# A change to a kernel

A Trainium2 kernel in raw Bass. Each change is traced through the code before it is run; then its result is given, and at the end why.

## The inputs

The reference program's inputs, by name, type and shape:

~~~text
L0_attn_X: float32 [4, 1024, 128]
L0_attn_Wq: float32 [128, 128]
L0_attn_bq: float32 [128]
L0_attn_Wk: float32 [128, 128]
L0_attn_bk: float32 [128]
L0_attn_Wv: float32 [128, 128]
L0_attn_bv: float32 [128]
L0_attn_Wo: float32 [128, 128]
L0_attn_bo: float32 [128]
L0_ffn_Wqkv: float32 [6, 128, 3072]
L0_ffn_q_scale: float32 [6, 64]
L0_ffn_k_scale: float32 [6, 64]
L0_ffn_Wo: float32 [6, 1024, 128]
L0_ffn_ln_g: float32 [6, 128]
L0_ffn_ln_b: float32 [6, 128]
L0_ffn_W1: float32 [6, 128, 682]
L0_ffn_b1: float32 [6, 682]
L0_ffn_W2: float32 [6, 341, 128]
L0_ffn_b2: float32 [6, 128]
L0_c: float32 [4, 128]
L0_wmod: float32 [128, 768]
~~~

## The kernel

This version passes the check below. Parts that the changes do not touch are left out, as marked.

~~~python
from contextlib import ExitStack
import numpy as np
import concourse.bass as bass
from concourse import mybir
F32 = mybir.dt.float32
BF16 = mybir.dt.bfloat16
F32R = mybir.dt.float32r
ALU = mybir.AluOpType
ACT = mybir.ActivationFunctionType
AX = mybir.AxisListType
P = 128
B, S, D = 4, 1024, 128
NT = S // P
H, DH = 16, 8
NL = 6
LH, LD = 16, 64
INNER = LH * LD
WIN = 32
FF = int(D * 4 * 2 / 3)
LN_EPS = 1e-5
MASKED = -1e30
QB = 64
KB = QB + WIN
CH = [(c * P, min(P, FF - c * P)) for c in range((FF + P - 1) // P)]
NPART = 3
NPROD = NPART * NPART * DH
MROW = 96
KROWS = MROW + 2
GH = 4
NG = B * H // GH
VW = 32
class Count:
    def __init__(self, sem, per=1):
        self.sem, self.per = sem, per
    def at(self, n, k=None):
        k = self.per if k is None else k
        if isinstance(n, tuple):
            base, off = n
            return base * self.per + (self.per * off + k)
        return self.per * n + k
    def wait(self, engine, n, k=None):
        engine.wait_ge(self.sem, self.at(n, k))
def build(nc, ins, out):
    pe, act, dve, pool, sp = nc.tensor, nc.scalar, nc.vector, nc.gpsimd, nc.sync
    whole = ExitStack()
    def sb(ctx, name, shape, dt=F32):
        return ctx.enter_context(nc.sbuf_tensor(name, shape, dt))
    def ps(ctx, name, shape, dt=F32):
        return ctx.enter_context(nc.psum_tensor(name, shape, dt))
    def count(ctx, name, per=1):
        return Count(ctx.enter_context(nc.semaphore(name)), per)
    X = sb(whole, "X", [P, B, NT, D])
    ident = sb(whole, "ident", [P, P])
    ident_b = sb(whole, "ident_b", [P, P], BF16)
    ones = sb(whole, "ones", [P, P])
    gate_b = sb(whole, "gate_b", [P, B, D])
    spare = sb(whole, "spare", [P, 1])
    x_mid = nc.dram_tensor("x_mid", [P, B, NT, D], F32, kind="Internal").ap()
    parts_d = [nc.dram_tensor(f"parts_{n}", [B, NPART, P, S], BF16, kind="Internal").ap() for n in "qk"]
    x_dram = ins["X"].rearrange("b (t p) c -> p b t c", p=P)
    out_dram = out.rearrange("b (t p) c -> p b t c", p=P)
    first = ExitStack()
    mod = sb(first, "mod", [P, 6, B, D])
    VA = sb(first, "VA", [P, B, NT, H, DH + 1])
    AO = sb(first, "AO", [P, B, NT, D])
    woT = sb(first, "woT", [P, D])
    rows = sb(first, "rows", [1, 2, D])
    with ExitStack() as c:
        cT = sb(c, "cT", [P, B])
        wmod = sb(c, "wmod", [P, 6 * D])
        sig = sb(c, "sig", [P, 3, B])
        modT = sb(c, "modT", [P, 6, B])
        tmp = sb(c, "tmp", [P, 2, 2, B])
        diag = sb(c, "diag", [P, 6, B, D])
        p_mod = ps(c, "p_mod", [P, 6, B])
        p_bc = ps(c, "p_bc", [P, 6, B, D])
        s_in = count(c, "s_in", 16)
        s_cst = count(c, "s_cst")
        s_v = count(c, "s_v")
        s_e = count(c, "s_e")
        s_m = count(c, "s_m")
        s_dg = count(c, "s_dg")
        s_bc = count(c, "s_bc")
        s_mc = count(c, "s_mc")
        for dst, src in ((cT[:, :], ins["cT"]), (wmod[:, :], ins["wmod"]), (X[:, :, :, :], x_dram),
                         (woT[:, :], ins["woT"]), (rows[:, 0, :], ins["bv"]), (rows[:, 1, :], ins["bo"])):
            sp.dma_start(dst, src).then_inc(s_in.sem, 16)
        pool.memset(ident[:, :], 0.0).then_inc(s_cst.sem, 1)
        pool.memset(ones[:, :], 1.0).then_inc(s_cst.sem, 1)
        pool.memset(VA[:, :, :, :, DH:DH + 1], 1.0).then_inc(s_cst.sem, 1)
        pool.wait_ge(s_cst.sem, 3)
        pool.affine_select(out=ident[:, :], in_=ident[:, :], compare_op=ALU.not_equal, fill=1.0,
                           base=0, pattern=[[-1, P]], channel_multiplier=1).then_inc(s_cst.sem, 1)
        act.wait_ge(s_in.sem, 16 * 6)
        act.activation(sig[:, 0, :], cT[:, :], ACT.Exp, scale=-1.0).then_inc(s_e.sem, 1)
        n_v = 0
        def step(ins_):
            nonlocal n_v
            n_v += 1
            ins_.then_inc(s_v.sem, 1)
            dve.wait_ge(s_v.sem, n_v)
        dve.wait_ge(s_cst.sem, 4)
        step(dve.tensor_copy(ident_b[:, :], ident[:, :]))
        dve.wait_ge(s_e.sem, 1)
        step(dve.tensor_scalar_add(sig[:, 1, :], sig[:, 0, :], 1.0))
        step(dve.reciprocal(sig[:, 2, :], sig[:, 1, :]))
        step(dve.tensor_tensor(out=sig[:, 0, :], in0=cT[:, :], in1=sig[:, 2, :], op=ALU.mult))
        pe.wait_ge(s_v.sem, n_v)
        pe.wait_ge(s_in.sem, 16 * 6)
        for j in range(6):
            mm = pe.matmul(p_mod[:, j, :], wmod[:, j * D:(j + 1) * D], sig[:, 0, :], start=True, stop=True)
        mm.then_inc(s_m.sem, 1)
        dve.wait_ge(s_m.sem, 1)
        step(dve.tensor_copy(modT[:, :, :], p_mod[:, :, :]))
        scales, gates = modT[:, 1:5:3, :], modT[:, 2:6:3, :]
        step(dve.tensor_scalar_add(scales, scales, 1.0))
        step(dve.tensor_scalar(tmp[:, 0, :, :], gates, -1.0, None, ALU.mult))
        step(dve.tensor_tensor(out=tmp[:, 0, :, :], in0=gates, in1=tmp[:, 0, :, :], op=ALU.max))
        step(dve.tensor_scalar_max(tmp[:, 0, :, :], tmp[:, 0, :, :], 0.25))
        step(dve.tensor_scalar(tmp[:, 1, :, :], gates, 0.0, 2.0, ALU.is_ge, ALU.mult))
        step(dve.tensor_scalar_add(tmp[:, 1, :, :], tmp[:, 1, :, :], -1.0))
        step(dve.tensor_tensor(out=gates, in0=tmp[:, 0, :, :], in1=tmp[:, 1, :, :], op=ALU.mult))
        for j in range(6):
            for b in range(B):
                dg = dve.tensor_scalar(diag[:, j, b, :], ident[:, :], modT[:, j, b:b + 1], None, ALU.mult)
            dg.then_inc(s_dg.sem, 1)
            s_dg.wait(pe, j)
            pe.matmul(p_bc[:, j, :, :], ones[:, :], diag[:, j, :, :], start=True, stop=True).then_inc(s_bc.sem, 1)
            s_bc.wait(act, j)
            act.activation(mod[:, j, :, :], p_bc[:, j, :, :], ACT.Copy).then_inc(s_mc.sem, 1)
        dve.wait_ge(s_mc.sem, 6)
        dve.tensor_copy(gate_b[:, :, :], mod[:, 5, :, :])
        nc.all_engine_barrier()
    CT = 4
    NC = B * NT // CT
    with ExitStack() as c:
        wT = [sb(c, f"w{n}T", [P, D]) for n in "qkv"]
        bias = sb(c, "bias_qk", [P, 2])
        stats = sb(c, "stats", [P, 2, CT, 6])
        mv = sb(c, "mv", [P, 2, CT, 2])
        power = sb(c, "power", [P, CT])
# ... lines 142 to 161 left out
        s_pd = [[count(c, f"s_pd{u}{n}", 16) for n in "qk"] for u in range(2)]
        for dst, src in ((wT[0][:, :], ins["wqT"]), (wT[1][:, :], ins["wkT"]), (wT[2][:, :], ins["wvT"]),
                         (bias[:, 0:1], ins["bq"]), (bias[:, 1:2], ins["bk"])):
            sp.dma_start(dst, src).then_inc(s_w.sem, 16)
        pool.memset(power[:, :], -0.5).then_inc(s_pw.sem, 1)
# ... lines 167 to 169 left out
        def layernorm(n, b, u, fresh):
# ... lines 171 to 190 left out
            for m, op in ((1, ALU.mult), (0, ALU.add)):
                s_ln.wait(dve, n, 5 - m)
                dve.tensor_tensor(out=hn[:, u, :, :], in0=hn[:, u, :, :],
                                  in1=mod[:, m, b, :].unsqueeze(1).broadcast_to([P, CT, D]),
                                  op=op).then_inc(s_ln.sem, 1)
        def chunk(n, b, u, fresh, more=True):
# ... lines 197 to 212 left out
                s_va.wait(pe, (n[0], n[1] - 2))
            for j in range(CT):
                pe.matmul(p_v[:, u, j, :], hT[:, u, j * P:(j + 1) * P], wT[2][:, :], start=True, stop=False)
                mm = pe.matmul(p_v[:, u, j, :], ones[0:1, :], rows[:, 0, :], start=False, stop=True)
            mm.then_inc(s_vp.sem, 1)
            for i in range(2):
                s_qk.wait(act, n, i + 1)
                if not fresh:
                    s_sp.wait(act, (n[0], n[1] - 2))
                act.activation(full[:, u, i, :], p_qk[:, u, i, :], ACT.Identity,
                               bias=bias[:, i:i + 1]).then_inc(s_full.sem, 1)
            s_vp.wait(act, n)
            act.activation(VA[:, b, CT * u:CT * u + CT, :, 0:DH],
                           p_v[:, u, :, :].rearrange("p t (h d) -> p t h d", d=DH),
                           ACT.Copy).then_inc(s_va.sem, 1)
            if more:
                layernorm((n[0], n[1] + 1), b + u, 1 - u, fresh and u == 0)
            for i in range(2):
                s_full.wait(dve, n, i + 1)
                if not fresh:
                    s_pd[u][i].wait(dve, (b, -1))
                k = 5 * i
                dve.tensor_copy(parts[:, u, i, 0, :], full[:, u, i, :]).then_inc(s_sp.sem, 1)
                s_sp.wait(dve, n, k + 1)
                dve.tensor_tensor(out=rest[:, i, :], in0=full[:, u, i, :], in1=parts[:, u, i, 0, :],
                                  op=ALU.subtract).then_inc(s_sp.sem, 1)
                s_sp.wait(dve, n, k + 2)
                dve.tensor_copy(parts[:, u, i, 1, :], rest[:, i, :]).then_inc(s_sp.sem, 1)
                s_sp.wait(dve, n, k + 3)
                dve.tensor_tensor(out=parts[:, u, i, 2, :], in0=rest[:, i, :], in1=parts[:, u, i, 1, :],
                                  op=ALU.subtract).then_inc(s_sp.sem, 2)
                s_sp.wait(sp, n, k + 5)
                sp.dma_start(parts_d[i][b, :, :, u * CT * P:(u + 1) * CT * P].rearrange("j p n -> p j n"),
                             parts[:, u, i, :, :]).then_inc(s_pd[u][i].sem, 16)
        layernorm((0, 0), 0, 0, True)
        for u in range(2):
            chunk((0, u), 0, u, True)
        with nc.Fori(1, B - 1) as b:
            for u in range(2):
                chunk((b * 2, u), b, u, False)
        for u in range(2):
            chunk((2 * (B - 1), u), B - 1, u, False, more=(u == 0))
        for u in range(2):
            for i in range(2):
                s_pd[u][i].wait(sp, B - 1)
        nc.all_engine_barrier()
    with ExitStack() as c:
        QA = sb(c, "QA", [KROWS, 2, 2, GH, 512], BF16)
        KA = sb(c, "KA", [KROWS, 2, GH, S], BF16)
        VG = sb(c, "VG", [P, 2, NT, GH, VW])
        E = sb(c, "E", [P, 4, GH, 512])
        negmax = sb(c, "negmax", [P, 2, GH, 4])
        nm = sb(c, "nm", [GH * 4, 2, P])
        nmb = sb(c, "nmb", [GH * 4, 2, 2, P], BF16)
        OE = sb(c, "OE", [P, 2, 512])
        rsum = sb(c, "rsum", [P, 2, 4, GH])
        p_max = ps(c, "p_max", [P, 2, S])
        p_s = ps(c, "p_s", [P, 2, 512])
        p_o = ps(c, "p_o", [P, 2, 512])
        HU = 16
        s_z = count(c, "s_z")
        s_ld = count(c, "s_ld", 16 * 3 * NPART * NPART)
        s_vg = count(c, "s_vg")
        s_mx = count(c, "s_mx", 2 * HU + 2)
        s_mr = count(c, "s_mr", 2 * HU + 2)
        s_mb = count(c, "s_mb", 4)
        s_md = count(c, "s_md", 64)
        s_st = count(c, "s_st", 64)
        s_ex = count(c, "s_ex", 64)
        s_pv = count(c, "s_pv", 16)
        s_oe = count(c, "s_oe", 2)
        s_ot = count(c, "s_ot", 2)
        s_rc = count(c, "s_rc", 2)
        s_ao = count(c, "s_ao", 2)
        pool.memset(QA[:, :, :, :, :], 0.0).then_inc(s_z.sem, 1)
        pool.memset(VG[:, :, :, :, :], 0.0).then_inc(s_z.sem, 1)
        dve.memset(KA[:, :, :, :], 0.0).then_inc(s_z.sem, 1)
        dve.wait_ge(s_z.sem, 3)
        dve.memset(KA[MROW:KROWS, :, :, :], 1.0).then_inc(s_z.sem, 1)
        sp.wait_ge(s_z.sem, 4)
        pool.wait_ge(s_z.sem, 4)
        pe.wait_ge(s_z.sem, 4)
        def add(n, d):
            return (n[0], n[1] + d) if isinstance(n, tuple) else n + d
        def heads(hg):
            return slice(hg * GH, hg * GH + GH) if isinstance(hg, int) else bass.ds(hg * GH, GH)
        def load(n, b, hg, p, reuse):
            if reuse:
                s_st.wait(sp, add(n, -2))
            for i in range(NPART):
                for j in range(NPART):
                    r = (i * NPART + j) * DH
                    q = parts_d[0][b, i].rearrange("(h d) n -> d h n", d=DH)
                    k = parts_d[1][b, j].rearrange("(h d) n -> d h n", d=DH)
                    for qh in range(2):
                        sp.dma_start(QA[r:r + DH, p, qh, :, :], q[:, heads(hg), qh * 512:(qh + 1) * 512])\
                            .then_inc(s_ld.sem, 16)
                    sp.dma_start(KA[r:r + DH, p, :, :], k[:, heads(hg), :]).then_inc(s_ld.sem, 16)
        def values(n, b, hg, p, reuse):
            if reuse:
                s_pv.wait(pool, add(n, -2))
            pool.tensor_copy(VG[:, p, :, :, 0:DH + 1], VA[:, b, :, heads(hg), :]).then_inc(s_vg.sem, 1)
        unit_log = {}
        def max_unit(n, p, qh, i, reuse, halves=(0, 1)):
            k = qh * (HU + 1) + i
            c_, qt = divmod(i, 4)
            if 0 in halves and (reuse or k >= 2):
                s_mr.wait(pe, n if k >= 2 else add(n, -1), k - 1 if k >= 2 else 2 * HU + 2 + k - 1)
            if i == 0 and qh == 0:
                s_ld.wait(pe, n)
            slot = k % 2
            for j in halves:
                mm = pe.matmul(p_max[:, slot, j * 512:(j + 1) * 512], QA[0:NPROD, p, qh, c_, qt * P:(qt + 1) * P],
                               KA[0:NPROD, p, c_, j * 512:(j + 1) * 512], start=True, stop=True)
            if 1 not in halves:
                return
            mm.then_inc(s_mx.sem, 1)
            s_mx.wait(dve, n, k + 1)
            dve.tensor_reduce(negmax[:, qh, c_, qt:qt + 1], p_max[:, slot, :], axis=AX.X, op=ALU.max,
                              negate=True).then_inc(s_mr.sem, 1)
        def max_rows(n, p, qh, reuse):
            k = qh * (HU + 1) + HU
            slot = k % 2
            s_mr.wait(pe, n, k)
            pe.transpose(p_max[0:GH * 4, slot, 0:P], negmax[:, qh, :, :].rearrange("p c q -> p (c q)"),
                         ident[:, :]).then_inc(s_mx.sem, 1)
            s_mx.wait(dve, n, k + 1)
            dve.tensor_copy(nm[:, qh, :], p_max[0:GH * 4, slot, 0:P]).then_inc(s_mr.sem, 1)
            s_mr.wait(dve, n, k + 1)
            if reuse:
# ... lines 343 to 348 left out
            for j in range(2):
                sp.dma_start(QA[MROW + j:MROW + j + 1, p, qh, :, :],
                             nmb[:, qh, j, :]).then_inc(s_md.sem, 16)
        def score(n, p, s, c_, reuse):
# ... lines 353 to 358 left out
            if kb == 0 and c_ == 0:
                s_md.wait(pe, n, 32 * (qh + 1))
            pe.matmul(p_s[:, i % 2, :], KA[:, p, c_, kb * P:(kb + 1) * P], QA[:, p, qh, c_, :],
                      start=True, stop=True).then_inc(s_st.sem, 1)
            s_st.wait(act, n, i + 1)
# ... lines 364 to 367 left out
        def weigh(n, p, s, reuse, halves=(0, 1)):
            qh, kb = divmod(s, 8)
            if kb == 0:
                if 0 not in halves:
                    return
                lo, hi = 0, 512
            else:
                lo, hi = 256 * halves[0], 256 * (halves[-1] + 1)
            s_ex.wait(pe, n, 4 * s + 4)
            if s == 0:
                s_vg.wait(pe, n)
            if kb == 0 and reuse:
                s_ao.wait(pe, add(n, -1), qh + 1)
            for c_ in range(GH):
                mm = pe.matmul(p_o[c_ * VW:(c_ + 1) * VW, qh, lo:hi], VG[:, p, kb, c_, :], E[:, s % 4, c_, lo:hi],
                               start=(kb == 0), stop=(kb == 7), skip_group_check=True)
            if hi == 512:
                mm.then_inc(s_pv.sem, 1)
        def result_copy(n, qh, reuse):
            s_pv.wait(dve, n, 8 * (qh + 1))
            if reuse:
                s_ot.wait(dve, add(n, -1), qh + 1)
            dve.tensor_copy(OE[:, qh, :], p_o[:, qh, :]).then_inc(s_oe.sem, 1)
        def result(n, b, hg, qh, reuse):
# ... lines 392 to 395 left out
            s_ot.wait(dve, n, qh + 1)
            o = p_o[:, qh, :].rearrange("p (q c w) -> p q c w", q=4, w=VW)
            dve.reciprocal(rsum[:, qh, :, :], o[:, :, :, DH]).then_inc(s_rc.sem, 1)
            s_rc.wait(dve, n, qh + 1)
            a = AO[:, b, 4 * qh:4 * qh + 4, :].rearrange("p q (g c d) -> p q g c d", g=H // GH, d=DH)
            a = a[:, :, hg, :, :]
            dve.tensor_tensor(out=a, in0=o[:, :, :, 0:DH],
                              in1=rsum[:, qh, :, :].unsqueeze(3).broadcast_to([P, 4, GH, DH]),
                              op=ALU.mult).then_inc(s_ao.sem, 1)
        def group(n, p, at, nxt, prev, reuse):
            for s in range(16):
# ... lines 407 to 440 left out
                if s == 11:
                    result(n, *at, 0, reuse)
        load(0, 0, 0, 0, False)
        values(0, 0, 0, 0, False)
        for i in range(HU):
            max_unit(0, 0, 0, i, False)
        max_rows(0, 0, 0, False)
        for i in range(4):
            max_unit(0, 0, 1, i, False)
        HG = H // GH
        where = [(g // HG, g % HG) for g in range(NG)]
        group(0, 0, where[0], where[1], None, False)
        group(1, 1, where[1], where[2], where[0], True)
        with nc.Fori(1, NG // 2 - 1) as it:
# ... lines 455 to 466 left out
    with ExitStack() as c:
# ... lines 468 to 486 left out
        def add(n, d):
            return (n[0], n[1] + d) if isinstance(n, tuple) else n + d
        def fetch(n, t):
            dve.tensor_scalar_mul(ao[:, :, :], AO[:, :, t, :], 1.0).then_inc(s_c.sem, 1)
        def product(n):
            s_c.wait(pe, n)
            for b in range(B):
                mm = pe.transpose(p_t[:, b, :], ao[:, b, :], ident[:, :])
            mm.then_inc(s_t.sem, 1)
            s_t.wait(act, n)
            act.activation(aoT[:, :, :], p_t[:, :, :], ACT.Copy).then_inc(s_tc.sem, 1)
            s_tc.wait(pe, n)
            for b in range(B):
                pe.matmul(p_w[:, b, :], aoT[:, b, :], woT[:, :], start=True, stop=False)
                mm = pe.matmul(p_w[:, b, :], ones[0:1, :], rows[:, 1, :], start=False, stop=True)
            mm.then_inc(s_w.sem, 1)
        def residual(n, t, more):
# ... lines 504 to 533 left out
            i.then_inc(s_d.sem, 1)
            s_d.wait(dve, n, 6)
            dve.tensor_tensor(out=X[:, :, t, :], in0=X[:, :, t, :], in1=mod[:, 4, :, :], op=ALU.mult)\
                .then_inc(s_d.sem, 1)
            s_d.wait(dve, n, 7)
            s_xm.wait(dve, n)
            dve.tensor_tensor(out=X[:, :, t, :], in0=X[:, :, t, :], in1=mod[:, 3, :, :], op=ALU.add)\
                .then_inc(s_d.sem, 1)
            s_d.wait(dve, n, 8)
        fetch(0, 0)
        product(0)
        with nc.Fori(0, NT - 1) as t:
            residual((t, 0), t, True)
        residual(NT - 1, NT - 1, False)
        nc.all_engine_barrier()
    first.close()
    layers(nc, ins, X, ident, ident_b, ones, spare, sb, ps, count)
    with ExitStack() as c:
        XM = sb(c, "XM", [P, B, NT, D])
        s_l = count(c, "s_l", 16)
        s_f = count(c, "s_f", 2)
        s_out = count(c, "s_out", 16)
        for b in range(B):
            sp.dma_start(XM[:, b, :, :], x_mid[:, b, :, :]).then_inc(s_l.sem, 16)
        for b in range(B):
            dve.tensor_tensor(out=X[:, b, :, :], in0=X[:, b, :, :],
                              in1=gate_b[:, b, :].unsqueeze(1).broadcast_to([P, NT, D]),
                              op=ALU.mult).then_inc(s_f.sem, 1)
            dve.wait_ge(s_f.sem, 2 * b + 1)
            dve.wait_ge(s_l.sem, 16 * B)
            dve.tensor_tensor(out=X[:, b, :, :], in0=X[:, b, :, :], in1=XM[:, b, :, :],
                              op=ALU.add).then_inc(s_f.sem, 1)
            s_f.wait(sp, b)
            sp.dma_start(out_dram[:, b, :, :], X[:, b, :, :]).then_inc(s_out.sem, 16)
        sp.wait_ge(s_out.sem, 16 * B)
    whole.close()
def layers(nc, ins, X, ident, ident_b, ones, spare, sb, ps, count):
    pe, act, dve, pool, sp = nc.tensor, nc.scalar, nc.vector, nc.gpsimd, nc.sync
    c = ExitStack()
    Wqkv = sb(c, "Wqkv", [P, 2, 2, 3 * INNER], F32R)
    share = 3 * INNER // NT
    Wraw = sb(c, "Wraw", [P, share])
    Wo = sb(c, "Wo", [P, 2, LH // 2, D])
    qks = sb(c, "qks", [P, 2, 2, 2, LD])
    W1 = sb(c, "W1", [P, 2 * FF])
    W2 = sb(c, "W2", [P, len(CH), D])
    b1 = sb(c, "b1", [P, 2, len(CH)])
    b2 = sb(c, "b2", [1, D])
    ln = sb(c, "ln", [P, 2])
    rope = sb(c, "rope", [P, NT, 2, 2, LD])
    tab = sb(c, "tab", [P, 2, 2, LD])
    mask = sb(c, "mask", [P, 2, 4 * KB], BF16)
    power = sb(c, "power3", [P, 2 * LH])
    begun = sb(c, "begun", [P, NT])
    xin = sb(c, "xin", [P, B, D])
    XS = sb(c, "XS", [P, B, 2, WIN + P + 1], F32R)
    QK = sb(c, "QK", [P, 2 * INNER])
    SQ = sb(c, "SQ", [P, 2 * INNER])
    T1 = sb(c, "T1", [P, 2, 2 * INNER])
    T2 = sb(c, "T2", [P, 2 * INNER])
    ss = sb(c, "ss", [P, 2, 2 * LH])
    rn = sb(c, "rn", [P, 2, 2 * LH])
    qT = sb(c, "qT", [P, LH // 2, P])
    kT = sb(c, "kT", [P, LH // 2, WIN + P])
    kH = sb(c, "kH", [P, B, LH // 2, WIN])
    E = sb(c, "Ew", [P, 2, LH, KB])
    mx = sb(c, "mx", [P, 2, LH])
    sm = sb(c, "sm", [P, 2, 2, LH])
    V = sb(c, "V", [KB, 2, INNER])
    ET = sb(c, "ET", [KB, LH, P])
    OT = sb(c, "OT", [P, LH // 2, P])
    x1 = sb(c, "x1", [P, B, D])
    FS = sb(c, "FS", [P, B, P + 1])
    fx = sb(c, "fx", [P, B, D])
    fst = sb(c, "fst", [P, B, 6])
    fmv = sb(c, "fmv", [P, B, 2])
    frs = sb(c, "frs", [P, B])
    fnT = sb(c, "fnT", [P, B * P])
    G = sb(c, "G", [P, 2, B * P])
    HH = sb(c, "HH", [P, len(CH), B * P])
    NR = 4
    R = ps(c, "R", [P, NR, 512])
    PS = ps(c, "PS", [P, 4, 512])
    names = dict(xi=1, tab=1, wsp=2, xT=1, hal=1, xs=2, xl=2, qk=4, qke=4, sq=1, t1=1, t2=1, ss=2, pw=1, ad=1, no=1,
                 tq=4, kh=1, te=6, s=2, mx=2, sub=2, ex=2, sum=1, rc=1, pn=1, vp=4, ve=4, pt=4, pe=4,
                 pv=2, oe=2, wo=1, x1=2, f1=1, fc=1, f1e=2, f2=1, f2e=1, fst=3, frs=1, fn=1, f3=1, f3e=1,
                 ff=6, g=3, hh=3, f5=1, fx=1)
    s = {k: count(c, "l_" + k, per) for k, per in names.items()}
    s_wa = count(c, "l_wa", 16 * 6)
    s_wr = count(c, "l_wr", 16)
    s_wf = count(c, "l_wf", 16 * 9)
    s_c = count(c, "l_c", 16 * 2)
    s_one = count(c, "l_one")
    s_w0 = count(c, "l_w0", 16 + 2)
    def load_attention(l, par):
        hf = LD // 2
        for dst, src in (
            (qks[:, par, 0, 0, :], ins["q_scale"][l].partition_broadcast(P)),
            (qks[:, par, 0, 1, :], ins["k_scale"][l].partition_broadcast(P)),
            (qks[:, par, 1, :, 0:hf], ins["qk_scale"][l, :, hf:LD].partition_broadcast(P)),
            (qks[:, par, 1, :, hf:LD], ins["qk_scale"][l, :, 0:hf].partition_broadcast(P)),
            (Wo[:, par, 0:4, :], ins["Wo"][l, 0:4 * P].rearrange("(a p) n -> p a n", p=P)),
            (Wo[:, par, 4:8, :], ins["Wo"][l, 4 * P:8 * P].rearrange("(a p) n -> p a n", p=P)),
        ):
            sp.dma_start(dst, src).then_inc(s_wa.sem, 16)
    def load_ff(l):
        for dst, src in (
            (W1[:, :], ins["W1"][l]),
            (W2[:, 0:2, :], ins["W2"][l, 0:2 * P].rearrange("(a p) n -> p a n", p=P)),
            (W2[0:FF - 2 * P, 2, :], ins["W2"][l, 2 * P:FF]),
            *((b1[0:w, :, i], ins["b1"][l].rearrange("(i f) -> f i", i=2)[lo:lo + w]) for i, (lo, w) in enumerate(CH)),
            (b2[:, :], ins["b2"][l].unsqueeze(0)),
            (ln[:, 0:1], ins["ln_g"][l].unsqueeze(1)),
            (ln[:, 1:2], ins["ln_b"][l].unsqueeze(1)),
        ):
            with nc.allow_non_contiguous_dma("small columns"):
                sp.dma_start(dst, src).then_inc(s_wf.sem, 16)
    class At:
        def __init__(self, u, first=False):
            self.u, self.first = u, first
            self.tile = u * B
            self.t, self.t_prev, self.t_next = u % NT, (u + NT - 1) % NT, (u + 1) % NT
            self.layer, self.par = u // NT, u // NT % 2
            self.par_prev = ((u + NT - 1) // NT + 1) % 2
        def time(self, d):
            return self.t if d >= 0 else self.t_prev
        def later(self, d):
            return (self.time(d) + NT - 1) // NT
        def before(self, d):
            return (self.u + NT + d) % NT
        def parity(self, d):
            return self.par if d >= 0 else self.par_prev
    waited = {}
    def wait_once(e, name, base, d, k):
        k = s[name].per if k is None else k
        if waited.get((e.engine, name), (-99, 0)) >= (d, k):
            return
        waited[e.engine, name] = (d, k)
        s[name].wait(e, (base, d), k)
    def wait(e, name, at, d, k=None):
        if not (at.first and d < 0):
            wait_once(e, name, at.tile, d, k)
    def waitf(e, name, at, k=None, d=-1):
        wait_once(e, name, at.u, d, k)
    def inc(i, name, n=1):
        return i.then_inc(s[name].sem, n)
    class Ring:
        def __init__(self):
            self.n, self.last = 0, [None] * NR
        def take(self, at):
            r = self.n % NR
            self.n += 1
            if self.last[r]:
                kind, name, d, k = self.last[r]
                if kind == "tile":
                    wait(pe, name, at, d, k)
                else:
                    waitf(pe, name, at, k, d)
            self.last[r] = None
            return r
        def read(self, r, name, d, k, kind="tile"):
            self.last[r] = (kind, name, d, k)
        def next_step(self):
            self.last = [x and (x[0], x[1], x[2] - (B if x[0] == "tile" else 1), x[3]) for x in self.last]
    ring = Ring()
    hc = D // 2
    def read_input(at, t, prev):
        if prev is not None:
            wait(dve, "xT", at, prev)
        inc(dve.tensor_scalar_mul(xin[:, :, :], X[:, :, t, :], 1.0), "xi")
    def rotary_table(at):
        wait(dve, "t2", at, -1)
        inc(dve.tensor_tensor(out=tab[:, :, :, :], in0=rope[:, at.t, :, :, :], in1=qks[:, at.par, :, :, :],
                              op=ALU.mult), "tab")
    def halo_x(at, d, t):
        b = d % B
        wait(dve, "vp", at, d - B)
        wait(dve, "xl", at, d - B)
        inc(dve.tensor_scalar(XS[:, b, :, 0:WIN + 1], XS[:, b, :, P:P + WIN + 1].bitcast(F32), begun[:, bass.ds(t, 1)], None,
                              ALU.mult), "hal")
# ... lines 714 to 728 left out
    def project(at, d, rows, bank, tokens, cols):
        for n, (i, j) in enumerate(((0, 0), (0, 1), (1, 0))):
            mm = pe.matmul(R[0:rows, bank, :], XS[:, d % B, i, tokens:tokens + rows],
                           Wqkv[:, at.parity(d), j, cols:cols + 512], start=(n == 0), stop=(n == 2))
        return mm
    def split_next(at):
        cols = bass.ds(at.t * share, share)
        part = [Wqkv[:, (at.layer + 1) % 2, j, cols] for j in range(2)]
        s_wr.wait(dve, (at.u, 0))
        inc(dve.tensor_scalar_mul(part[0], Wraw[:, :], 1.0), "wsp")
        waitf(dve, "wsp", at, 1, 0)
        inc(dve.tensor_tensor(out=part[1], in0=Wraw[:, :], in1=part[0].bitcast(F32), op=ALU.subtract), "wsp")
    def project_qk(at, d, js):
        b = d % B
        wait(pe, "xl", at, d)
        for j in js:
            r = ring.take(at)
            inc(project(at, d, P, r, WIN, j * 512), "qk")
            wait(act, "qk", at, d, j + 1)
            if j == 0:
                wait(act, "t2", at, d - 1)
                wait(act, "sq", at, d - 1)
            inc(act.activation(QK[:, j * 512:(j + 1) * 512], R[:, r, :], ACT.Copy), "qke")
            ring.read(r, "qke", d, j + 1)
    def view_qk(a):
        return a.rearrange("p (i h e) -> p i h e", i=2, e=LD)
    def square(at, d):
        wait(act, "qke", at, d)
        wait(act, "ss", at, d - 1, 1)
        inc(act.activation(SQ[:, :], QK[:, :], ACT.Square), "sq")
    def rotate_cos(at, d):
        wait(dve, "qke", at, d)
        wait(dve, "tq", at, d - 2)
        waitf(dve, "tab", at, d=0)
        inc(dve.tensor_tensor(out=view_qk(T1[:, d % 2, :]), in0=view_qk(QK[:, :]),
                              in1=tab[:, 0].unsqueeze(2).broadcast_to([P, 2, LH, LD]), op=ALU.mult), "t1")
    def rotate_sin(at, d):
        p, hf = d % 2, LD // 2
        q, t2 = view_qk(QK[:, :]), view_qk(T2[:, :])
        wait(dve, "ad", at, d - 1)
        for j in range(2):
            i = dve.tensor_tensor(out=t2[:, :, :, j * hf:(j + 1) * hf], in0=q[:, :, :, (1 - j) * hf:(2 - j) * hf],
                                  in1=tab[:, 1, :, j * hf:(j + 1) * hf].unsqueeze(2).broadcast_to([P, 2, LH, hf]),
                                  op=ALU.mult)
        inc(i, "t2")
        wait(pool, "t2", at, d)
        inc(pool.tensor_tensor(out=T1[:, p, :], in0=T1[:, p, :], in1=T2[:, :], op=ALU.add), "ad")
    def norms(at, d):
        p = d % 2
        wait(dve, "sq", at, d)
        inc(dve.reduce_sum(ss[:, p, :], SQ[:, :].rearrange("p (h e) -> p h e", e=LD), axis=AX.X), "ss")
        wait(dve, "ss", at, d, 1)
        inc(dve.tensor_scalar_max(ss[:, p, :], ss[:, p, :], 1e-24), "ss")
        wait(pool, "ss", at, d, 2)
        inc(pool.tensor_tensor(out=rn[:, p, :], in0=ss[:, p, :], in1=power[:, :], op=ALU.pow), "pw")
    def normalise(at, d):
        p = d % 2
        wait(dve, "ad", at, d)
        wait(dve, "pw", at, d)
        t1 = T1[:, p, :].rearrange("p (h e) -> p h e", e=LD)
        inc(dve.tensor_tensor(out=t1, in0=t1, in1=rn[:, p, :].unsqueeze(2).broadcast_to([P, 2 * LH, LD]),
                              op=ALU.mult), "no")
    def halo_k(at, d):
        b = d % B
        wait(dve, "s", at, d - 1)
        wait(dve, "te", at, d - B)
        inc(dve.tensor_scalar(kT[:, :, 0:WIN], kH[:, b, :, :], begun[:, bass.ds(at.time(d), 1)], None,
                              ALU.mult), "kh")
# ... lines 797 to 815 left out
    def scores(at, d, hf):
# ... lines 817 to 820 left out
        for par in range(2):
            bank, o = 2 * hf + par, par * LD
            pe.matmul(PS[:, bank, 0:4 * KB], ident_b[:, :], mask[:, at.later(d), :], start=True, stop=False,
                      skip_group_check=True)
            for g in range(2):
                for j in range(4):
                    pair = 4 * hf + j
                    mm = pe.matmul(PS[g * QB:(g + 1) * QB, bank, j * KB:(j + 1) * KB],
                                   qT[o:o + LD, pair, g * QB:(g + 1) * QB],
                                   kT[o:o + LD, pair, g * QB:g * QB + KB],
                                   start=False, stop=True, skip_group_check=True)
        inc(mm, "s")
        view = PS[:, 2 * hf:2 * hf + 2, 0:4 * KB].rearrange("p a (j k) -> p a j k", k=KB)
# ... lines 834 to 838 left out
        if hf == 0:
            wait(dve, "pt", at, d - 2)
        inc(dve.tensor_tensor(out=e, in0=view, in1=m.unsqueeze(3).broadcast_to([P, 2, 4, KB]),
                              op=ALU.subtract), "sub")
    def exponentials(at, d, hf):
        wait(act, "sub", at, d, hf + 1)
        e = E[:, d % 2, 8 * hf:8 * hf + 8, :]
        inc(act.activation(e, e, ACT.Exp), "ex")
    def divide(at, d):
        p = d % 2
        wait(dve, "ex", at, d)
        inc(dve.reduce_sum(sm[:, p, 0, :], E[:, p, :, :], axis=AX.X), "sum")
        wait(dve, "sum", at, d)
        wait(dve, "pn", at, d - 2)
        inc(dve.reciprocal(sm[:, p, 1, :], sm[:, p, 0, :]), "rc")
        wait(pool, "rc", at, d)
        inc(pool.tensor_tensor(out=E[:, p, :, :], in0=E[:, p, :, :],
                               in1=sm[:, p, 1, :].unsqueeze(2).broadcast_to([P, LH, KB]), op=ALU.mult), "pn")
    def project_v(at, d):
        b = d % B
        for j in range(4):
            g, half = divmod(j, 2)
            r = ring.take(at)
            inc(project(at, d, KB, r, g * QB, 2 * INNER + half * 512), "vp")
            wait(act, "vp", at, d, j + 1)
            inc(act.activation(V[:, g, half * 512:(half + 1) * 512], R[0:KB, r, :], ACT.Copy), "ve")
            ring.read(r, "ve", d, j + 1)
    def transpose_e(at, d):
        p = d % 2
        wait(pe, "pn", at, d)
        for j in range(4):
            r = ring.take(at)
            for i in range(4):
                mm = pe.transpose(R[0:KB, r, i * P:(i + 1) * P], E[:, p, 4 * j + i, :], ident[:, :])
            inc(mm, "pt")
            wait(act, "pt", at, d, j + 1)
            inc(act.activation(ET[:, 4 * j:4 * j + 4, :], R[0:KB, r, :].rearrange("p (i n) -> p i n", i=4),
                               ACT.Copy), "pe")
            ring.read(r, "pe", d, j + 1)
# ... lines 878 to 909 left out
    def ff_carry(at, d):
        if type(at.u) is not int or at.u + d > 0:
            waitf(dve, "f2", at, None, d - 1)
            waitf(dve, "f1e", at, None, d - 1)
        inc(dve.tensor_scalar(FS[hc:D, :, 0:1], FS[hc:D, :, P:P + 1], begun[hc:D, bass.ds(at.before(d), 1)], None,
                              ALU.mult), "fc")
    def ff_shift(at, d):
        r = ring.take(at)
        wait(pe, "x1", at, B * d + B - 1, 2)
        for b in range(B):
            mm = pe.transpose(R[:, r, b * P:(b + 1) * P], x1[:, b, :], ident[:, :])
        inc(mm, "f1")
        waitf(act, "fc", at, None, d)
        waitf(act, "f1", at, None, d)
        src = R[:, r, :].rearrange("p (b n) -> p b n", b=B)
        inc(act.activation(FS[0:hc, :, 0:P], src[0:hc], ACT.Copy), "f1e")
        inc(act.activation(FS[hc:D, :, 1:P + 1], src[hc:D], ACT.Copy), "f1e")
        ring.read(r, "f1e", d, 2, "step")
    def ff_tokens(at, d):
        waitf(pe, "f1e", at, None, d)
        waitf(pe, "fc", at, None, d)
        r = ring.take(at)
        for b in range(B):
            mm = pe.transpose(R[:, r, b * P:(b + 1) * P], FS[:, b, 0:P], ident[:, :])
        inc(mm, "f2")
        waitf(dve, "f2", at, None, d)
        inc(dve.tensor_copy(fx[:, :, :], R[:, r, :].rearrange("p (b n) -> p b n", b=B)), "f2e")
        ring.read(r, "f2e", d, 1, "step")
# ... lines 938 to 946 left out
        inc(i, "fst")
        waitf(dve, "fst", at, 2, d)
        inc(dve.tensor_scalar_add(fmv[:, :, 1:2], fmv[:, :, 1:2], LN_EPS), "fst")
        waitf(pool, "fst", at, 3, d)
        inc(pool.tensor_tensor(out=frs[:, :], in0=fmv[:, :, 1], in1=power[:, 0:B], op=ALU.pow), "frs")
    def ff_scale(at, d):
        waitf(dve, "frs", at, None, d)
        for b in range(B):
            i = dve.tensor_scalar(fx[:, b, :], fx[:, b, :], fmv[:, b, 0:1], frs[:, b:b + 1],
                                  ALU.subtract, ALU.mult)
        inc(i, "fn")
    def ff_norm(at, d):
        for e in (pe, act, dve):
            if isinstance(at.u, int):
                s_wf.wait(e, (at.u + d) // NT)
            else:
                s_wf.wait(e, ((at.u + (NT + d)) // NT, -1))
        waitf(pe, "fn", at, None, d)
        r = ring.take(at)
        for b in range(B):
            mm = pe.transpose(R[:, r, b * P:(b + 1) * P], fx[:, b, :], ident[:, :])
        inc(mm, "f3")
        waitf(act, "f3", at, None, d)
        inc(act.activation(fnT[:, :], R[:, r, :], ACT.Identity, bias=ln[:, 1:2], scale=ln[:, 0:1]), "f3e")
        ring.read(r, "f3e", d, 1, "step")
    def ff_up(at, d):
        waitf(pe, "f3e", at, None, d)
        for i, (lo, w) in enumerate(CH):
            rg = ring.take(at)
            inc(pe.matmul(R[0:w, rg, :], W1[:, FF + lo:FF + lo + w], fnT[:, :], start=True, stop=True), "ff")
            ra = ring.take(at)
            inc(pe.matmul(R[0:w, ra, :], W1[:, lo:lo + w], fnT[:, :], start=True, stop=True), "ff")
            waitf(act, "ff", at, 2 * i + 1, d)
            if i > 1:
                waitf(act, "hh", at, i - 1, d)
            inc(act.activation(G[0:w, i % 2, :], R[0:w, rg, :], ACT.Gelu, bias=b1[0:w, 1, i:i + 1]), "g")
            ring.read(rg, "g", d, i + 1, "step")
            waitf(dve, "ff", at, 2 * i + 2, d)
            waitf(dve, "g", at, i + 1, d)
            inc(dve.scalar_tensor_tensor(HH[0:w, i, :], R[0:w, ra, :], b1[0:w, 0, i:i + 1], G[0:w, i % 2, :],
                                         ALU.add, ALU.mult), "hh")
            ring.read(ra, "hh", d, i + 1, "step")
    def ff_down(at, d):
        waitf(pe, "hh", at, None, d)
        r = ring.take(at)
        for b in range(B):
            for i, (lo, w) in enumerate(CH):
                pe.matmul(R[:, r, b * P:(b + 1) * P], HH[0:w, i, b * P:(b + 1) * P], W2[0:w, i, :],
                          start=(i == 0), stop=False)
            mm = pe.matmul(R[:, r, b * P:(b + 1) * P], ones[0:1, :], b2[:, :], start=False, stop=True)
        inc(mm, "f5")
        waitf(dve, "f5", at, None, d)
        xt = X[:, :, at.before(d), :]
        inc(dve.tensor_tensor(out=xt, in0=xt, in1=R[:, r, :].rearrange("p (b n) -> p b n", b=B),
                              op=ALU.add), "fx")
        ring.read(r, "fx", d, 1, "step")
        ring.n += 2
    def step(at, new=True, slots=B, ff=2):
        waited.clear()
        for d in range(slots):
            mid = (d >= 2 or not at.first) and (new or d < 2)
            after = (d >= 1 or not at.first) and (new or d < 1)
            old = (d >= 3 or not at.first) and (new or d < 3)
            def feed_forward(slot, part, before, banks=1):
                if d == slot:
                    if ff >= before:
                        part(at, -before)
                    else:
                        ring.n += banks
            if new and d == B - 1:
                read_input(at, at.t_next, d)
            if old:
                project_v(at, d - 3)
            else:
                ring.n += 4
            feed_forward(3, ff_shift, 1)
            feed_forward(0, ff_norm, 2)
            feed_forward(1, ff_up, 2, 6)
            if mid:
                scores(at, d - 2, 0)
            feed_forward(3, ff_tokens, 1)
            if mid:
                scores(at, d - 2, 1)
                exponentials(at, d - 2, 0)
            feed_forward(3, ff_stats, 1, 0)
            if after:
                normalise(at, d - 1)
            if new and d == 0:
                for e in (pe, dve):
                    s_wa.wait(e, (at.layer, 0))
                if not at.first:
                    waitf(pe, "wsp", at, None, -1)
            if new:
                project_qk(at, d, (0, 1))
            else:
                ring.n += 2
            if mid:
# ... lines 1044 to 1054 left out
                halo_k(at, d - 1)
            feed_forward(2, ff_down, 2, 3)
            if new:
                project_qk(at, d, (3,))
                if d == 0:
                    rotary_table(at)
                rotate_cos(at, d)
            else:
                ring.n += 1
            if new:
                rotate_sin(at, d)
                square(at, d)
            feed_forward(3, ff_scale, 1, 0)
            if old:
                attend(at, d - 3)
            else:
                ring.n += 2
            if after:
                transpose_qk(at, d - 1)
            else:
                ring.n += 4
            if new:
                halo_x(at, d + 1, at.t if d < B - 1 else at.t_next)
            if old:
                output(at, d - 3)
            else:
                ring.n += 1
            if new:
                input_T(at, d + 1)
            else:
                ring.n += 1
            feed_forward(2, ff_carry, 1, 0)
            if new:
                norms(at, d)
            if new and d == B - 1:
                split_next(at)
        ring.next_step()
    sp.dma_start(rope[:, :, :, :, :], ins["rope"]).then_inc(s_c.sem, 16)
    sp.dma_start(mask[:, :, :], ins["mask"]).then_inc(s_c.sem, 16)
    first_w = T1[:, :, :].rearrange("p a n -> p (a n)")[:, 0:3 * INNER]
    sp.dma_start(first_w, ins["Wqkv"][0]).then_inc(s_w0.sem, 16)
    load_attention(0, 0)
    load_ff(0)
    pool.memset(power[:, :], -0.5).then_inc(s_one.sem, 1)
    pool.memset(kH[:, :, :, :], 0.0).then_inc(s_one.sem, 1)
    pool.memset(FS[:, :, :], 0.0).then_inc(s_one.sem, 1)
    pool.memset(begun[:, 0:1], 0.0).then_inc(s_one.sem, 1)
    pool.memset(begun[:, 1:NT], 1.0).then_inc(s_one.sem, 1)
    dve.wait_ge(s_one.sem, 5)
    for j in range(2):
        dve.tensor_scalar_mul(XS[:, :, j, P:P + WIN + 1], FS[:, :, 0:WIN + 1], 1.0).then_inc(s_one.sem, 1)
    for e in (pool, dve, act, pe):
        e.wait_ge(s_one.sem, 7)
    for e in (pe, dve):
        s_c.wait(e, 0)
    steps = NL * NT
    read_input(At(0, True), 0, None)
    s_w0.wait(dve, 0, 16)
    dve.tensor_scalar_mul(Wqkv[:, 0, 0, :], first_w, 1.0).then_inc(s_w0.sem, 1)
    s_w0.wait(dve, 0, 17)
    dve.tensor_tensor(out=Wqkv[:, 0, 1, :], in0=first_w, in1=Wqkv[:, 0, 0, :].bitcast(F32),
                      op=ALU.subtract).then_inc(s_w0.sem, 1)
    for e in (pe, dve):
        s_w0.wait(e, 0)
    halo_x(At(0, True), 0, 0)
    input_T(At(0, True), 0)
    step(At(0, True), ff=0)
    step(At(1), ff=1)
    start = (ring.n % NR, list(ring.last))
    with nc.Fori(2, steps, engines=[e.engine for e in (pe, act, dve, pool)]) as u:
        step(At(u))
        assert start == (ring.n % NR, ring.last), (start, ring.n % NR, ring.last)
    end = At(steps)
    step(end, new=False, slots=3)
    ring.last = [x and (x[0], x[1], x[2] + (B if x[0] == "tile" else 1), x[3]) for x in ring.last]
    for part in (ff_shift, ff_tokens, ff_stats, ff_scale, ff_norm, ff_up, ff_down):
        part(end, -1)
    def reload_ff(l):
        wait_at = (l * NT, -1)
        if isinstance(l, int):
            sp.wait_ge(s["f5"].sem, s["f5"].at(l * NT - 1))
        else:
            s["f5"].wait(sp, wait_at)
        load_ff(l)
    def load_share(l, t, following):
        u = l * NT + t
        if isinstance(u, int):
            if u > 0:
                s["wsp"].wait(sp, u - 1)
        else:
            s["wsp"].wait(sp, (u, -1))
        cols = slice(t * share, (t + 1) * share) if isinstance(t, int) else bass.ds(t * share, share)
        sp.dma_start(Wraw[:, :], ins["Wqkv"][following][:, cols]).then_inc(s_wr.sem, 16)
    def reload(l, following):
        load_share(l, 0, following)
        if isinstance(l, int):
            if l > 0:
                sp.wait_ge(s["wo"].sem, s["wo"].at(l * NT * B - 1))
        else:
            s["wo"].wait(sp, (l * (NT * B), -1))
# ... lines 1155 to 1160 left out
        with nc.Fori(2, NT, engines=[sp.engine]) as t:
# ... lines 1162 to 1197 left out
def kernel(**inputs):
# ... lines 1199 to 1202 left out
    arrays = {
# ... lines 1204 to 1208 left out
        "Wo": a["L0_ffn_Wo"], "ln_g": a["L0_ffn_ln_g"], "ln_b": a["L0_ffn_ln_b"], "W1": a["L0_ffn_W1"],
        "b1": a["L0_ffn_b1"], "W2": a["L0_ffn_W2"], "b2": a["L0_ffn_b2"], "cT": a["L0_c"].T,
        "wmod": a["L0_wmod"], "rope": rope, "mask": mask.astype(mybir.dt.np(BF16)),
    }
    arrays = {k: np.ascontiguousarray(v) for k, v in arrays.items()}
    nc = bacc.Bacc("TRN2", target_bir_lowering=False, num_devices=1)
    ins = {k: nc.dram_tensor(f"in_{k}", v.shape, mybir.dt.from_np(v.dtype), kind="ExternalInput").ap()
           for k, v in arrays.items()}
    out = nc.dram_tensor("out", (B, S, D), F32, kind="ExternalOutput").ap()
    build(nc, ins, out)
    r = run_bass_kernel_spmd(nc, [{f"in_{k}": v for k, v in arrays.items()}], core_ids=[0])
    return r.results[0]["out"]
~~~

## The check

Each version is built for the chip and then run in the instruction-level simulator with its race detector on. The run must end, and the outputs must be finite and agree with the reference within bounds. A version can fail by a data race, a semaphore race, a deadlock, NaN or inf, wrong values, a read of memory that it has not written, or a refusal by the build. The simulator fills memory that was never written with NaN and refuses most reads of bytes that still belong to an earlier tile.

## Change 1, to the kernel above

~~~diff
--- before.py
+++ after.py
@@ -22,6 +22,7 @@
 QB = 64
 KB = QB + WIN
 CH = [(c * P, min(P, FF - c * P)) for c in range((FF + P - 1) // P)]
+LASTW = CH[-1][1]
 NPART = 3
 NPROD = NPART * NPART * DH
 MROW = 96
@@ -65,6 +66,10 @@
     AO = sb(first, "AO", [P, B, NT, D])
     woT = sb(first, "woT", [P, D])
     rows = sb(first, "rows", [1, 2, D])
+    QA = sb(first, "QA", [KROWS, 2, 2, GH, 512], BF16)
+    KA = sb(first, "KA", [KROWS, 2, GH, S], BF16)
+    VG = sb(first, "VG", [P, 2, NT, GH, VW])
+    s_z = count(first, "s_z")
     with ExitStack() as c:
         cT = sb(c, "cT", [P, B])
         wmod = sb(c, "wmod", [P, 6 * D])
@@ -91,6 +96,11 @@
         pool.wait_ge(s_cst.sem, 3)
         pool.affine_select(out=ident[:, :], in_=ident[:, :], compare_op=ALU.not_equal, fill=1.0,
                            base=0, pattern=[[-1, P]], channel_multiplier=1).then_inc(s_cst.sem, 1)
+        pool.memset(QA[:, :, :, :, :], 0.0).then_inc(s_z.sem, 1)
+        pool.memset(VG[:, :, :, :, :], 0.0).then_inc(s_z.sem, 1)
+        pool.memset(KA[0:MROW, :, :, :], 0.0).then_inc(s_z.sem, 1)
+        pool.wait_ge(s_z.sem, 3)
+        pool.memset(KA[MROW:KROWS, :, :, :], 1.0).then_inc(s_z.sem, 1)
         act.wait_ge(s_in.sem, 16 * 6)
         act.activation(sig[:, 0, :], cT[:, :], ACT.Exp, scale=-1.0).then_inc(s_e.sem, 1)
         n_v = 0
@@ -257,9 +267,6 @@
                 s_pd[u][i].wait(sp, B - 1)
         nc.all_engine_barrier()
     with ExitStack() as c:
-        QA = sb(c, "QA", [KROWS, 2, 2, GH, 512], BF16)
-        KA = sb(c, "KA", [KROWS, 2, GH, S], BF16)
-        VG = sb(c, "VG", [P, 2, NT, GH, VW])
         E = sb(c, "E", [P, 4, GH, 512])
         negmax = sb(c, "negmax", [P, 2, GH, 4])
         nm = sb(c, "nm", [GH * 4, 2, P])
@@ -270,7 +277,6 @@
         p_s = ps(c, "p_s", [P, 2, 512])
         p_o = ps(c, "p_o", [P, 2, 512])
         HU = 16
-        s_z = count(c, "s_z")
         s_ld = count(c, "s_ld", 16 * 3 * NPART * NPART)
         s_vg = count(c, "s_vg")
         s_mx = count(c, "s_mx", 2 * HU + 2)
@@ -284,11 +290,6 @@
         s_ot = count(c, "s_ot", 2)
         s_rc = count(c, "s_rc", 2)
         s_ao = count(c, "s_ao", 2)
-        pool.memset(QA[:, :, :, :, :], 0.0).then_inc(s_z.sem, 1)
-        pool.memset(VG[:, :, :, :, :], 0.0).then_inc(s_z.sem, 1)
-        dve.memset(KA[:, :, :, :], 0.0).then_inc(s_z.sem, 1)
-        dve.wait_ge(s_z.sem, 3)
-        dve.memset(KA[MROW:KROWS, :, :, :], 1.0).then_inc(s_z.sem, 1)
         sp.wait_ge(s_z.sem, 4)
         pool.wait_ge(s_z.sem, 4)
         pe.wait_ge(s_z.sem, 4)
@@ -578,7 +579,6 @@
     W1 = sb(c, "W1", [P, 2 * FF])
     W2 = sb(c, "W2", [P, len(CH), D])
     b1 = sb(c, "b1", [P, 2, len(CH)])
-    b2 = sb(c, "b2", [1, D])
     ln = sb(c, "ln", [P, 2])
     rope = sb(c, "rope", [P, NT, 2, 2, LD])
     tab = sb(c, "tab", [P, 2, 2, LD])
@@ -642,7 +642,7 @@
             (W2[:, 0:2, :], ins["W2"][l, 0:2 * P].rearrange("(a p) n -> p a n", p=P)),
             (W2[0:FF - 2 * P, 2, :], ins["W2"][l, 2 * P:FF]),
             *((b1[0:w, :, i], ins["b1"][l].rearrange("(i f) -> f i", i=2)[lo:lo + w]) for i, (lo, w) in enumerate(CH)),
-            (b2[:, :], ins["b2"][l].unsqueeze(0)),
+            (W2[LASTW:LASTW + 1, len(CH) - 1, :], ins["b2"][l].unsqueeze(0)),
             (ln[:, 0:1], ins["ln_g"][l].unsqueeze(1)),
             (ln[:, 1:2], ins["ln_b"][l].unsqueeze(1)),
         ):
@@ -991,9 +991,9 @@
         r = ring.take(at)
         for b in range(B):
             for i, (lo, w) in enumerate(CH):
-                pe.matmul(R[:, r, b * P:(b + 1) * P], HH[0:w, i, b * P:(b + 1) * P], W2[0:w, i, :],
-                          start=(i == 0), stop=False)
-            mm = pe.matmul(R[:, r, b * P:(b + 1) * P], ones[0:1, :], b2[:, :], start=False, stop=True)
+                w += (i == len(CH) - 1)
+                mm = pe.matmul(R[:, r, b * P:(b + 1) * P], HH[0:w, i, b * P:(b + 1) * P], W2[0:w, i, :],
+                               start=(i == 0), stop=(i == len(CH) - 1))
         inc(mm, "f5")
         waitf(dve, "f5", at, None, d)
         xt = X[:, :, at.before(d), :]
@@ -1100,11 +1100,14 @@
     pool.memset(FS[:, :, :], 0.0).then_inc(s_one.sem, 1)
     pool.memset(begun[:, 0:1], 0.0).then_inc(s_one.sem, 1)
     pool.memset(begun[:, 1:NT], 1.0).then_inc(s_one.sem, 1)
-    dve.wait_ge(s_one.sem, 5)
+    pool.wait_ge(s_one.sem, 5)
+    lo = LASTW // 32 * 32
+    pool.memset(HH[lo:lo + 32, len(CH) - 1, :], 1.0).then_inc(s_one.sem, 1)
+    dve.wait_ge(s_one.sem, 6)
     for j in range(2):
         dve.tensor_scalar_mul(XS[:, :, j, P:P + WIN + 1], FS[:, :, 0:WIN + 1], 1.0).then_inc(s_one.sem, 1)
     for e in (pool, dve, act, pe):
-        e.wait_ge(s_one.sem, 7)
+        e.wait_ge(s_one.sem, 8)
     for e in (pe, dve):
         s_c.wait(e, 0)
     steps = NL * NT
~~~

### Trace

1. The diff in order.
 - `LASTW = CH[-1][1]`: a new constant.
 - `QA`, `KA`, `VG` and semaphore `s_z` move from the attention context to `first`.
 - Their memsets move to `pool` in the opening phase. `KA` is now set in two disjoint pieces, and the two `dve` memsets and the `dve` wait on `s_z` go away. Three waits for 4 stay.
 - `b2` (SBUF) is removed. Its DMA now targets `W2[LASTW:LASTW + 1, 2, :]`.
 - `ff_down` drops the `ones` by `b2` matmul and widens the last chunk by one row of `HH` and `W2`.
 - In the `layers` setup, `pool` waits on `s_one`, sets 32 rows of `HH` to 1.0, and the thresholds rise to 6 and 8.

2. Constants. `FF = int(128*8/3)` is 341, so `CH` is (0,128), (128,128), (256,85). `LASTW` is 85, and `FF - 2 * P` is also 85. Row 85 exists in a 128-partition `W2`.

3. Space with the longer lifetimes. Per partition, `QA` is 2\*2\*4\*512\*2 = 16384 bytes, `KA` 16384 and `VG` 2\*8\*4\*32\*4 = 8192, so 40960 in all. `whole` holds X 16384, the three matrices 1280, `gate_b` 2048 and `spare`, near 19.7 KB. The rest of `first` is 12288 + 18432 + 16384 + 512 + 1024 = 48640. Together this is about 109 KB of the roughly 208 KiB that the Trainium skill's SBUF page leaves usable. The opening context adds about 15.6 KB, and the attention context has the same total as before. The tile lists of the projection and residual contexts are partly left out. Near 100 KB is free for each, and the visible uses (`full`, `parts`, `hn`, `ao`, `aoT`) are a few KB to 12 KB apiece. No visible shortage.

4. Initial values. Do the memsets cover the same bytes? `QA` and `VG` are whole. `KA[0:MROW]` covers rows 0 to 95 with 0.0, and `KA[MROW:KROWS]` rows 96 and 97 with 1.0. The former version wrote 0.0 over all 98 rows and then 1.0 over the last two; the final contents are identical. Partition starts are 0 and 96 with counts 96 and 2. `pool` may write SBUF, and no PSUM is involved.

5. `s_z` arithmetic. `pool` increments three times, waits for 3, then increments a fourth time. The wait for 3 needs all three earlier completions, since the fourth increment is issued behind it. It can therefore be met, and by one set of increments only. In the attention phase `sp.wait_ge(s_z.sem, 4)`, `pool.wait_ge(s_z.sem, 4)` and `pe.wait_ge(s_z.sem, 4)` remain, so the `load` DMAs, the `VG` copies and the matmul reads all follow the memsets. `dve` and `act` lost no needed wait: the printed `dve` work there touches `negmax`, `nm`, `OE`, `rsum`, `AO`, and `act` fills `E`. Parts of `group`, `score`, `max_rows` and `result` are left out and are not guessed at.

6. Neighbours of the added memsets on `pool`. They follow the `affine_select`, whose increment takes `s_cst` to 4. `dve.wait_ge(s_cst.sem, 4)` is unchanged, and none of the new instructions touches `s_cst`. The Q7 cores do not wait for one another between Pool instructions, as the Trainium skill's GPSIMD page warns. Here every new memset has bytes of its own, so that does not matter. A deadlock would need `pool` to wait on another engine or on its own later work before the barrier, and it waits only for its own earlier work.

7. Lifetime of `first`. It closes after the residual phase's `nc.all_engine_barrier()`. By then every reader of `QA`, `KA`, `VG` has run in the attention phase, and `s_z` has no waiter left. The `layers` buffers that take over those bytes are first written after the barrier.

8. The bias row in `W2`. `load_ff` issues W1, two W2 pieces, three b1 pieces, the b2 row and two `ln` columns: 1 + 2 + 3 + 1 + 2 = 9, matching `s_wf` at 16\*9. The destination is `[1, 128]`, and so is `ins["b2"][l].unsqueeze(0)`. `W2[0:85, 2]` and `W2[85:86, 2]` do not overlap, so the two DMAs need no order between them. `pe` waits for the full `s_wf` count in `ff_norm`, which precedes `ff_down` on the same queue.

9. Can a reload overwrite the bias row while it is being read? `reload_ff` waits on `f5` before `load_ff`. In `ff_down` the `f5` increment sits on `mm`, which after the loops is the matmul with b=3, i=2. It is the last one issued; the Trainium skill's TensorE page says matmuls complete in program order. So that increment covers all twelve reads of `W2`.

10. `ff_down` shapes and accumulation. For i = 0 and 1, `w` is 128; for i = 2, `w` becomes 85 + True = 86. Rebinding `w` does not alter `CH`, and the next b starts from 85 again. The operands are `HH[0:86, 2, 128 columns]` and `W2[0:86, 2, 128 columns]`, both starting at partition 0, both fp32. Groups for b = 0 to 3 run one after another in one bank: start at i = 0, stop at i = 2. The bank-wide clear by the next start affects only finished groups, whose data stays. The result is the sum over 341 rows plus row 85 times `b2`.

11. Who writes `HH` row 85? `lo` is 85 // 32 \* 32 = 64, so the memset covers rows 64 to 95 of chunk 2, all 512 columns. `ff_up` uses `CH` unmodified, so it writes `HH[0:85, 2, :]` and never row 85. The row stays 1.0 through every trip: the first `ff_up`, a middle one, and the last after the loop. Rows 86 to 95 are not read by the printed code. Rows 64 to 84 hold 1.0 only until the first `hh` write, which precedes the first read through `waitf(pe, "hh", at, None, d)`.

12. Could that memset race with the first `hh` write or the row's first read? `s_one`: five pool increments, the pool waits for 5, the sixth comes with the `HH` memset, and `dve` waits for 6. Two `XS` writes bring 8, and `pool`, `dve`, `act`, `pe` all wait for 8 before the first step. Both `dve` writes and `pe` reads of `HH` follow. The total 6 + 2 = 8 is exact, and no wait can be met by a different set: 5 cannot include the sixth, and 6 cannot include the `dve` pair, which is behind it.

13. Leftover uses of removed names. `b2[:, :]` was used only in the DMA and in the removed matmul as far as printed. `ones` remains in use elsewhere and as a parameter. Numerically, only the place where the bias joins the fp32 sum changes.

14. Weighing. No printed line gives a race, an unmet wait, an unwritten read or an illegal operand. The riskiest new access is the read of `HH` row 85. It is closed by `pool.memset(HH[lo:lo + 32, len(CH) - 1, :], 1.0)` with `e.wait_ge(s_one.sem, 8)`, and by `HH[0:w, i, :]` keeping w = 85 in `ff_up`. The residual doubt lies in the left-out tile lists. The forecast is a pass.

Verdict before the run: it passes the check (chance of passing: 92 in 100).

### Result

The version passed the check.

## Why change 1 passed

A near version failed with a data race:

~~~text
RaceCondition: Serialization hazard (Pool instruction with Q7 core 4 writing SBUF partitions 64-79 then Pool instruction with Q7 core 0 writing SBUF partitions 64-79): the earlier instruction is Pool instruction #51 and engine Pool is only synchronized with Pool instructions through #47 when the current instruction issues; two Q7 cores both reading, or both writing, the same 16 SBUF partitions at the same time can corrupt data and hang the Pool engine (seen on trn2 hardware). Make the Pool engine wait for the earlier instruction's completion before it issues the current one.
Earlier instruction:
[cut]
~~~

From that version to this one:

~~~diff
--- before.py
+++ after.py
@@ -1100,7 +1100,8 @@
     pool.memset(FS[:, :, :], 0.0).then_inc(s_one.sem, 1)
     pool.memset(begun[:, 0:1], 0.0).then_inc(s_one.sem, 1)
+    pool.memset(begun[:, 1:NT], 1.0).then_inc(s_one.sem, 1)
+    pool.wait_ge(s_one.sem, 5)
     lo = LASTW // 32 * 32
     pool.memset(HH[lo:lo + 32, len(CH) - 1, :], 1.0).then_inc(s_one.sem, 1)
-    pool.memset(begun[:, 1:NT], 1.0).then_inc(s_one.sem, 1)
     dve.wait_ge(s_one.sem, 6)
     for j in range(2):
~~~

The easiest place to break is `pool.memset(HH[lo:lo + 32, len(CH) - 1, :], 1.0)`. With `lo` = 64, its Q7 cores are counted from partition 64, so core 0 writes 64–79. The preceding memsets of `power`, `kH`, `FS` and `begun` start at partition 0, where core 4 writes 64–79. Different tensors, but two cores on the same 16 partitions. `pool.wait_ge(s_one.sem, 5)` keeps it right: all five earlier memsets have completed before the `HH` one issues.

The near version lacked that wait and issued the `HH` memset straight after `pool.memset(begun[:, 0:1], 0.0)`. Its message names core 4, then core 0, both writing 64–79, with Pool synchronized only through #47. Instruction #51 is likely that `begun` memset; the message names no tensor. The `begun[:, 1:NT]` memset also moved in front of the wait, which makes the threshold 5 reachable.

The rule comes from the message. The Trainium skill's GPSIMD page supports its basis: consecutive Pool instructions are no barrier between cores.

The same hazard threatens `pool.memset(KA[MROW:KROWS, :, :, :], 1.0)`, where core 0 writes partitions 96–97, which core 6 writes in the memsets of `QA` and `VG` before it (`KA[0:MROW]` ends at partition 95). `pool.wait_ge(s_z.sem, 3)` covers it; no run of a version without that wait is shown.

On a chip. No chip run of this version is shown, and a pass in the simulator leaves that open.

The trace in hindsight. The outcome was right, but the real risk was not closed. Step 12 came nearest: it recounts 5, 6 and 8 correctly, yet uses the wait for 5 only as arithmetic and never as the guard between Q7 cores.

Step 6 is false in "every new memset has bytes of its own, so that does not matter". Separate bytes do not suffice: core 6 of the `QA` and `VG` memsets and core 0 of the `KA[MROW:KROWS]` memset both write within partitions 96–111, and only `pool.wait_ge(s_z.sem, 3)` parts them. Step 14 accordingly ranks the read of `HH` row 85 as riskiest, while the near version broke at the write.

The space sums in step 3 recount to 40960, 48640 and about 109 KB. Step 3 rested on left-out tile lists and step 5 on partly left-out bodies; the pass settles both for the check.

To carry over. When a Pool memset with a nonzero start partition is added after Pool instructions that start at 0, count its Q7 cores from its own start and check that Pool waits for the earlier completions, even if the tensors differ.
